# A change to a kernel

A Trainium2 kernel in raw Bass. Each change is traced through the code before it is run; then its result is given, and at the end why.

## The inputs

From the reference program:

~~~python
kernel_name = 'mk_macaron_d2_jaxref_r8_fcd4b0'
~~~

The reference program's inputs, by name, type and shape:

~~~text
L0_attn_x: float32 [16, 256, 128]
L0_attn_Wq: float32 [256, 128]
L0_attn_bq: float32 [256]
L0_attn_Wk: float32 [256, 128]
L0_attn_bk: float32 [256]
L0_attn_Wv: float32 [128, 128]
L0_attn_bv: float32 [128]
L0_attn_Wo: float32 [128, 128]
L0_attn_bo: float32 [128]
L0_attn_head_norm_w: float32 [16, 8]
L0_attn_lq1: float32 [16, 8]
L0_attn_lk1: float32 [16, 8]
L0_attn_lq2: float32 [16, 8]
L0_attn_lk2: float32 [16, 8]
L0_ffn_router_w: float32 [8, 128]
L0_ffn_experts_bias: float32 [8]
L0_ffn_w1: float32 [8, 128, 256]
L0_ffn_w3: float32 [8, 128, 256]
L0_ffn_w2: float32 [8, 256, 128]
L0_ffn_sw1: float32 [1, 128, 256]
L0_ffn_sw3: float32 [1, 128, 256]
L0_ffn_sw2: float32 [1, 256, 128]
L1_attn_q_w: float32 [128, 128]
L1_attn_k_w: float32 [128, 128]
L1_attn_v_w: float32 [128, 128]
L1_attn_o_w: float32 [128, 128]
L1_attn_cs_w1: float32 [32, 128]
L1_attn_cs_b1: float32 [32]
L1_attn_cs_w2: float32 [16, 32]
L1_attn_cs_b2: float32 [16]
L1_attn_decay_params: float32 [16, 8]
L1_ffn_ln_gamma: float32 [128]
L1_ffn_ln_beta: float32 [128]
L1_ffn_fc1_q: int32 [128, 512]
L1_ffn_fc1_scales: float32 [1, 512]
L1_ffn_fc1_bias: float32 [512]
L1_ffn_fc2_q: int32 [512, 128]
L1_ffn_fc2_scales: float32 [4, 128]
L1_ffn_fc2_bias: float32 [128]
~~~

## The kernel

This version passes the check below. Parts that the changes do not touch are left out, as marked.

~~~python
from contextlib import ExitStack
import numpy as np
import concourse.bass as bass
from concourse import mybir
F32 = mybir.dt.float32
F32R = mybir.dt.float32r
F16 = mybir.dt.float16
BF16 = mybir.dt.bfloat16
I32 = mybir.dt.int32
ALU = mybir.AluOpType
ACT = mybir.ActivationFunctionType
AX = mybir.AxisListType
P = 128
TG = 4
GN = TG * P
# ... lines 16 to 18 left out
SLOT = 256
SLOTS = 39
ROW = 2 * P + 4
# ... lines 22 to 26 left out
        self.engine, self.sem, self.n = engine, sem, 0
# ... lines 28 to 32 left out
class Names:
# ... lines 34 to 40 left out
    def sem(self, name):
        sem = self.nc.alloc_semaphore(f"{self.prefix}_{name}")
        self.sems.append(sem)
        return sem
    def sb(self, name, shape, dt):
        return self.ctx.enter_context(self.nc.sbuf_tensor(f"{self.prefix}_{name}", shape, dt))
    def ps(self, name, shape, dt):
        return self.ctx.enter_context(self.nc.psum_tensor(f"{self.prefix}_{name}", shape, dt))
# ... lines 49 to 55 left out
        self.engine, self.sem, self.per_round = engine, sem, per_round
    def begin(self, g):
        self.g, self.k = g, 0
    def __call__(self, instruction, apart=None):
# ... lines 60 to 68 left out
class ExpertWeights:
    def __init__(self, nc, ctx, w, tiles):
        self.w = w
        D, E = w["router_T"].shape
        NE, H = E + 1, w["w1"].shape[2]
        NC = H // P
        nm = Names(nc, ctx, "exp")
        self.up_hi = nm.sb("up_hi", [P, NE, 2, H], F16)
        self.up_lo = nm.sb("up_lo", [P, NE, 2, H], F16)
        self.down_hi = nm.sb("down_hi", [P, NE, NC, P], F16)
        self.down_lo = nm.sb("down_lo", [P, NE, NC, P], F16)
# ... lines 80 to 98 left out
        self.before = nm.sb("before", [P, P], F32)
# ... lines 100 to 102 left out
        self.xs = nc.dram_tensor("exp_xs", [rows, ROW], F16, kind="Internal").ap()
# ... lines 104 to 106 left out
    def load_consts(self, sp):
        w, E = self.w, self.region.shape[1]
        sp.dma_start(self.router[:], w["router_T"]).then_inc(self.consts_in, 16)
        sp.dma_start(self.rbias[:], w["router_bias"].broadcast_to([P, E])).then_inc(self.consts_in, 16)
        sp.dma_start(self.before[:], w["earlier"]).then_inc(self.consts_in, 16)
        sp.dma_start(self.region[:], w["region"].broadcast_to([P, E])).then_inc(self.consts_in, 16)
        sp.dma_start(self.slot_row[:], w["slot_row"].broadcast_to([P, SLOTS])).then_inc(self.consts_in, 16)
# ... lines 114 to 116 left out
def sorted_moe(nc, tag, x, ident, neghalf, made, ew, first_layer, fetched_here, x_in=None, later=None, deq=None, ahead=0):
# ... lines 118 to 120 left out
    H = ew.up_hi.shape[3]
    NC = H // P
    NT = x.shape[1] - TG
    NG = NT // TG
# ... lines 125 to 133 left out
    def tiles_of(b):
        return slice(BATCHES[b][0] * TG, BATCHES[b][1] * TG)
# ... lines 136 to 145 left out
    with ExitStack() as ctx:
        nm = Names(nc, ctx, tag)
        if first_layer:
            up = nm.sb("up", [P, NE, 2, H], F32)
            down = nm.sb("down", [P, NE, NC, P], F32)
# ... lines 151 to 201 left out
        if deq:
            w1 = nm.sb("w1", list(deq.hi1.shape), F32)
            w1g = nm.sb("w1g", list(deq.hi1.shape), F32)
# ... lines 205 to 268 left out
        def _(sp):
            if first_layer:
# ... lines 271 to 274 left out
                sp.dma_start(down[:, 0:E], w["w2"].rearrange("e (c p) d -> p e c d", p=P)).then_inc(down_in, 16)
                sp.dma_start(down[:, E], w["sw2"][0].rearrange("(c p) d -> p c d", p=P)).then_inc(down_in, 16)
            if later:
                later.load(sp)
            if first_layer:
                sp.wait_ge(zeroed, 2)
                spare = ew.xs[E * REGION:E * REGION + P * PAD]
                sp.dma_start(spare.rearrange("(p r) d -> p (r d)", p=P), ew.zeros[:]).then_inc(spare_in, 16)
            def fetch_rows(s):
# ... lines 284 to 287 left out
                sp.dma_start(xg[:, s % XR], ew.xs[bass.ds(row, SLOT)].rearrange("(j p) d -> p j d", p=P)).then_inc(row_in[s % XR], 16)
# ... lines 289 to 301 left out
        def _(pool):
# ... lines 303 to 306 left out
            def scatter(g):
# ... lines 308 to 311 left out
                for t in range(g * TG, (g + 1) * TG):
                    for k in range(2):
                        nc.gpsimd.indirect_dma_start(
                            out=ew.xs, out_offset=bass.IndirectOffsetOnAxis(ap=rows[:, k, t:t + 1], axis=0),
                            in_=xh_of(g)[:, t - g * TG], in_offset=None).then_inc(scattered, 16)
            def pads():
                pool.wait_ge(pads_ready, 1)
                for k, unit in enumerate((PAD, 1)):
                    nc.gpsimd.indirect_dma_start(
                        out=ew.xs.rearrange("(n r) d -> n (r d)", r=unit),
# ... lines 322 to 349 left out
        def _(a):
# ... lines 351 to 370 left out
            def shared_act(g):
                for c in range(NC):
                    n = g * NC + c
# ... lines 374 to 377 left out
            def shared_high(g):
                for c in range(NC):
                    n = g * NC + c
                    a.wait_ge(s_h, n + 1)
                    if n >= HR:
                        a.wait_ge(s_done, (n - HR) // NC + 1)
# ... lines 384 to 436 left out
        def _(dve):
            step = Steps(dve, dve_own, 0)
            step.begin(0)
            def statistics(g):
# ... lines 441 to 444 left out
                step(last, made)
                for t in range(g * TG, (g + 1) * TG):
                    last = nc.vector.bn_aggr(mv[:, t], stats[:, t])
                step(last)
                nc.vector.tensor_scalar(var[:, g * TG:(g + 1) * TG], mv[:, g * TG:(g + 1) * TG, 1], LN_EPS, None,
                                        ALU.add).then_inc(var_ready, 1)
            def shift_of(g):
                dve.wait_ge(rstd_ready, g - ahead + 1)
                tiles = slice(g * TG, (g + 1) * TG)
                nc.vector.scalar_tensor_tensor(shift[:, tiles], mv[:, tiles, 0], -1.0, rstd[:, tiles], ALU.mult,
                                               ALU.mult).then_inc(shift_ready, 1)
            def low(g):
                dve.wait_ge(xn_hi, g - ahead + 1)
                rows_of = xh_of(g)
                nc.vector.tensor_tensor(rows_of[:, :, P:2 * P], xn[:, g % 2], rows_of[:, :, 0:P], ALU.subtract).then_inc(xn_lo, 1)
            def first_of_equals(k, values, b):
                n = size_of(b)
                flat = "p t e -> p (t e)"
                step(nc.vector.tensor_reduce(top[:, k, 0:n], values[:, 0:n], op=ALU.max, axis=AX.X))
                step(nc.vector.tensor_tensor(equal[:, 0:n], values[:, 0:n], top[:, k, 0:n].unsqueeze(2).broadcast_to([P, n, E]), ALU.is_equal))
                step(nc.vector.tensor_tensor_scan(count[:, 0:n].rearrange(flat), going[:, 0:n].rearrange(flat), equal[:, 0:n].rearrange(flat),
                                                  0.0, ALU.mult, ALU.add))
                step(nc.vector.scalar_tensor_tensor(chosen[:, k, 0:n], count[:, 0:n], 1.0, equal[:, 0:n], ALU.is_equal, ALU.mult))
            def route(b):
                n, tiles = size_of(b), tiles_of(b)
                dve.wait_ge(logits_in_psum, BATCHES[b][1] - ahead)
                step(nc.vector.tensor_tensor(logits[:, 0:n], r_ps[:, tiles], ew.rbias[:].unsqueeze(1).broadcast_to([P, n, E]), ALU.add))
                first_of_equals(0, logits, b)
                step(nc.vector.scalar_tensor_tensor(rest[:, 0:n], chosen[:, 0, 0:n], LAST, logits[:, 0:n], ALU.mult, ALU.add))
                first_of_equals(1, rest, b)
                nc.vector.tensor_tensor(either[:, b, 0:n], chosen[:, 0, 0:n], chosen[:, 1, 0:n], ALU.add).then_inc(either_ready, 1)
                nc.vector.tensor_tensor(gap[:, tiles], top[:, 0, 0:n], top[:, 1, 0:n], ALU.subtract).then_inc(gap_ready, 1)
                step(nc.vector.tensor_tensor(rest[:, 0:n], chosen[:, 0, 0:n], ew.region[:].unsqueeze(1).broadcast_to([P, n, E]), ALU.mult))
                words = xh_of(BATCHES[b][0], n // TG)[:, :, 2 * P:].bitcast(F32)
                nc.vector.tensor_reduce(words[:, :, 0], rest[:, 0:n], op=ALU.add, axis=AX.X)
            def place_rows(b):
                n, tiles = size_of(b), tiles_of(b)
                dve.wait_ge(ranks_in_psum, b + 1)
                step(nc.vector.tensor_tensor(base[:, 0:n], c_ps[:, b % 2, 0:n], run[:].unsqueeze(1).broadcast_to([P, n, E]), ALU.add))
                nc.vector.tensor_tensor(placed[:, :, 0:n], chosen[:, :, 0:n], base[:, 0:n].unsqueeze(1).broadcast_to([P, 2, n, E]), ALU.mult)
                step(nc.vector.tensor_tensor(run[:], run[:], c_ps[:, b % 2, n], ALU.add))
                with nc.allow_low_precision(reason="whole numbers below 2**24"):
                    nc.vector.tensor_reduce(rows[:, :, tiles], placed[:, :, 0:n], op=ALU.add, axis=AX.X).then_inc(rows_ready, 1)
            def make_pads():
                step(nc.vector.tensor_tensor(ends[:], run[:], ew.pad_of[:, 0:E], ALU.mult))
                step(nc.vector.tensor_reduce(end[:], ends[:], op=ALU.add, axis=AX.X))
                place, spare = ew.pad_of[:, E:E + 1], ew.pad_of[:, E + 1:E + 2]
                nc.vector.tensor_tensor(one_row[:], end[:], place, ALU.add)
                step(nc.vector.tensor_scalar(end_up[:], end[:], float(PAD - 1), None, ALU.add))
                step(nc.vector.tensor_scalar(end_up[:], end_up[:], PAD.bit_length() - 1, None, ALU.logical_shift_right))
                nc.vector.tensor_tensor(pad_rows[:, 0:1], end_up[:], place, ALU.add)
                nc.vector.tensor_tensor(to_spare[:], spare, one_row[:], ALU.subtract)
                step(nc.vector.tensor_scalar(covered[:], end_up[:], float(PAD), None, ALU.mult))
                step(nc.vector.tensor_tensor(covered[:], one_row[:], covered[:], ALU.is_ge))
                step(nc.vector.tensor_tensor(to_spare[:], to_spare[:], covered[:], ALU.mult))
                nc.vector.tensor_tensor(pad_rows[:, 1:2], one_row[:], to_spare[:], ALU.add).then_inc(pads_ready, 1)
            def make_tables():
                slot_no = ew.slot_row[:].unsqueeze(2).broadcast_to([P, SLOTS, E])
                step(nc.vector.tensor_tensor(n_of[:], run[:], ew.region[:], ALU.subtract))
                nslots = NT * P // SLOT
                step(nc.vector.tensor_tensor(filled[:], n_of[:].unsqueeze(2).broadcast_to([P, E, nslots]),
                                             ew.slot_row[:, 0:nslots].unsqueeze(1).broadcast_to([P, E, nslots]), ALU.is_gt))
                step(nc.vector.tensor_reduce(slots_of[:], filled[:], op=ALU.add, axis=AX.X))
                step(nc.vector.tensor_scalar(slots_of[:], slots_of[:], float(SLOT), None, ALU.mult))
                nc.vector.tensor_scalar(jump[:], slots_of[:], -1.0, float(REGION), ALU.mult, ALU.add)
                step(nc.vector.tensor_tensor_scan(upto[:], all_one[:], slots_of[:], 0.0, ALU.mult, ALU.add))
                step(nc.vector.tensor_tensor(passed[:], slot_no, upto[:].unsqueeze(1).broadcast_to([P, SLOTS, E]), ALU.is_ge))
                with nc.allow_low_precision(reason="whole numbers below 2**24"):
                    nc.vector.tensor_reduce(expert_tab[:], passed[:], op=ALU.add, axis=AX.X)
                step(nc.vector.tensor_tensor(moved[:], passed[:], jump[:].unsqueeze(1).broadcast_to([P, SLOTS, E]), ALU.mult))
                step(nc.vector.tensor_reduce(slot_at[:], moved[:], op=ALU.add, axis=AX.X))
                step(nc.vector.tensor_tensor(slot_at[:], slot_at[:], ew.slot_row[:], ALU.add))
                step(nc.vector.tensor_scalar(own_region[:], expert_tab[:], float(REGION), None, ALU.mult))
                nc.vector.tensor_copy(row_tab[:], slot_at[:]).then_inc(tables_ready, 1)
            def gates():
                dve.wait_ge(tgap_ready, 1)
                nc.vector.tensor_scalar(gate[:, 0, 0:NT], tgap[:], 0.25, 0.25, ALU.mult, ALU.add)
                step(nc.vector.tensor_scalar(gate[:, 1, 0:NT], tgap[:], -0.25, 0.25, ALU.mult, ALU.add))
            def split_low(e, n):
                dve.wait_ge(up_hi_done, n + 1)
                nc.vector.tensor_tensor(ew.up_lo[:, e], up[:, e], ew.up_hi[:, e], ALU.subtract).then_inc(up_split, 1)
            def split_down(part):
                dve.wait_ge(down_in, 32)
                step(nc.vector.tensor_copy(ew.down_hi[:, part], down[:, part]))
                nc.vector.tensor_tensor(ew.down_lo[:, part], down[:, part], ew.down_hi[:, part], ALU.subtract).then_inc(down_split, 1)
            def shared_h(g):
                for c in range(NC):
                    n = g * NC + c
# ... lines 533 to 536 left out
                    nc.vector.tensor_tensor(h[:, c], act[:, c], u_ps[:, c], ALU.mult).then_inc(s_h, 1)
            def shared_low(g):
                for c in range(NC):
                    n = g * NC + c
                    dve.wait_ge(s_hi, n + 1)
                    if n >= HR:
                        dve.wait_ge(s_done, (n - HR) // NC + 1)
                    nc.vector.tensor_tensor(h_lo[:, n % HR], h[:, c], h_hi[:, n % HR], ALU.subtract).then_inc(s_lo, 1)
            def shared_add(g):
# ... lines 546 to 551 stand in the diff
                nc.vector.scalar_tensor_tensor(w1[:], q1[:], -128.0, s1[:], ALU.add, ALU.mult).then_inc(w1_ready, 1)
                dve.wait_ge(w1_ready, 1)
                nc.vector.tensor_scalar(w1g[:], w1[:], cols[:, 0:1], None, ALU.mult).then_inc(deq_own, 1)
# ... lines 555 to 561 stand in the diff
                nc.vector.tensor_tensor(deq.lo1[:], w1g[:], deq.hi1[:].bitcast(F32), ALU.subtract)
            def keep_gT(s):
                dve.wait_ge(gT_in_psum, s + 1)
                if s >= 2:
                    dve.wait_ge(u_ready, s - 1)
                nc.vector.tensor_copy(xgT[:, s % 2].rearrange("p a n -> p (a n)"), t_ps[:, s % 2, 0:2 * SLOT]).then_inc(gT_ready, 1)
            def address(s):
                words = xg[:, s % XR, :, 2 * P:].bitcast(F32)
                step(nc.vector.scalar_tensor_tensor(place[:, s % 2], words[:, :, 0], own_region[:, s:s + 1], words[:, :, 1],
                                                    ALU.not_equal, ALU.add))
                nc.vector.tensor_tensor(dest[:, s], place[:, s % 2], ew.own_row[:, s], ALU.min).then_inc(dest_ready, 1)
            def slot_low(s):
# ... lines 574 to 576 left out
                nc.vector.tensor_tensor(h_lo[:, s % HR], h[:, s % 2], h_hi[:, s % HR], ALU.subtract).then_inc(lo_ready, 1)
# ... lines 578 to 610 left out
            if first_layer:
# ... lines 612 to 614 left out
                nc.vector.tensor_copy(pad_words[:, :, P + 1], ew.pad_of[:, E + 2:E + 3].broadcast_to([P, PAD])).then_inc(zeroed, 1)
                nc.vector.tensor_copy(ew.earlier[:], ew.before[:])
                nc.vector.tensor_copy(ew.ident_h[:], ident[:])
                step(nc.vector.tensor_copy(ew.router_hi[:], ew.router[:]))
                nc.vector.tensor_tensor(ew.router_lo[:], ew.router[:], ew.router_hi[:], ALU.subtract).then_inc(router_split, 1)
# ... lines 620 to 626 left out
            for g in range(0 if ahead else NG + 3):
# ... lines 628 to 648 left out
                if first_layer and g == 1:
                    split_down(slice(E, NE))
                if first_layer and g == NG:
                    split_down(slice(0, E))
            if deq:
# ... lines 654 to 682 left out
        def _(pe):
# ... lines 684 to 692 left out
            def router_product(g):
# ... lines 694 to 696 left out
                for t in range(TG):
                    cols = slice(t * P, (t + 1) * P)
                    out = r_ps[:, g * TG + t]
                    parts = [(0, ew.router_hi), (0, ew.router_lo), (1, ew.router_hi)]
                    for i, (part, r) in enumerate(parts):
                        last = nc.tensor.matmul(out, xT[:, g, part, cols], r[:], start=(i == 0), stop=(i == 2))
                last.then_inc(logits_in_psum, 1)
            def ranks(b):
# ... lines 705 to 709 left out
                nc.tensor.matmul(c_ps[:, b % 2, 0:n + 1].rearrange(flat), ew.earlier[:], either[:, b, 0:n + 1].rearrange(flat),
                                 start=True, stop=False, skip_group_check=True)
                for d in range(1, n + 1):
                    last = nc.tensor.matmul(c_ps[:, b % 2, d:n + 1].rearrange(flat), ew.ones[:], either[:, b, 0:n + 1 - d].rearrange(flat),
                                            start=False, stop=(d == n), skip_group_check=True)
                last.then_inc(ranks_in_psum, 1)
            def shared_up(g):
                for c in range(NC):
                    n = g * NC + c
                    for which, ps, done in ((0, g_ps, s_g), (1, u_ps, s_u)):
                        if n >= 2:
                            pe.wait_ge(s_act if which == 0 else s_h, n - 1)
                        cols = slice(c * P, (c + 1) * P)
                        for i, (wt, part) in enumerate(((ew.up_hi, 0), (ew.up_hi, 1), (ew.up_lo, 0))):
                            last = nc.tensor.matmul(ps[:, c], wt[:, E, which, cols], xT[:, g, part], start=(i == 0), stop=(i == 2))
                        last.then_inc(done, 1)
            def shared_down(g):
                pe.wait_ge(s_lo, (g + 1) * NC)
                if g >= 1:
                    pe.wait_ge(s_added, g)
                for t in range(TG):
                    n = 0
                    cols = slice(t * P, (t + 1) * P)
                    for c in range(NC):
                        k = (g * NC + c) % HR
                        for hp, wp in ((h_hi, ew.down_hi), (h_hi, ew.down_lo), (h_lo, ew.down_hi)):
                            last = nc.tensor.matmul(o_ps[:, 0, cols], hp[:, k, cols], wp[:, E, c],
                                                    start=(n == 0), stop=(n == 3 * NC - 1))
# ... lines 738 to 751 left out
            def expert_up(s):
                e = experts[s]
                pe.wait_ge(gT_ready, s + 1)
                for which, ps, done in ((0, g_ps, g_ready), (1, u_ps, u_ready)):
                    if s >= 2:
                        pe.wait_ge(act_ready if which == 0 else h_ready, s - 1)
                    for c in range(NC):
# ... lines 759 to 765 left out
            def expert_down(s):
# ... lines 767 to 770 left out
                for j in range(J):
                    n = 0
                    for c in range(NC):
                        cols = slice(c * SLOT + j * P, c * SLOT + (j + 1) * P)
                        for hp, wp in ((h_hi, ew.down_hi), (h_hi, ew.down_lo), (h_lo, ew.down_hi)):
                            rhs = wp[:, bass.ds(e, 1), c].rearrange("p a d -> p (a d)")
                            last = nc.tensor.matmul(o_ps[:, s % 2, j * P:(j + 1) * P], hp[:, s % HR, cols], rhs,
                                                    start=(n == 0), stop=(n == 3 * NC - 1))
# ... lines 779 to 814 left out
            if deq:
                pe.wait_ge(w1_ready, 1)
                for c in range(deq.NC):
                    last = nc.tensor.matmul(o_ps[:, 1, c:c + 1], w1[:, c * P:(c + 1) * P], later.cols[:, 1:2], start=True, stop=True)
# ... lines 819 to 831 left out
class DiffWeights:
    def __init__(self, nc, ctx, w):
        self.w = w
        nm = Names(nc, ctx, "later")
        D, QKV = w["wqkv"].shape
        HD = w["rope_cos"].shape[2]
# ... lines 838 to 847 left out
    def load(self, sp):
        w = self.w
        sp.dma_start(self.wqkv[:], w["wqkv"]).then_inc(self.diff_in, 16)
        sp.dma_start(self.qkv_bias[:], w["qkv_bias"].broadcast_to(self.qkv_bias.shape)).then_inc(self.diff_in, 16)
        sp.dma_start(self.diff_wo[:], w["wo_T"]).then_inc(self.diff_in, 16)
        sp.dma_start(self.wo_bias[:], w["wo_bias"].broadcast_to([P, P])).then_inc(self.diff_in, 16)
# ... lines 854 to 857 left out
        sp.dma_start(self.lam_in[:], w["lam"].unsqueeze(0).broadcast_to(self.lam_in.shape)).then_inc(self.diff_in, 16)
    DIFF_LOADS = 9 * 16
class LastWeights:
    def __init__(self, nc, ctx, w):
# ... lines 862 to 864 left out
        nm = Names(nc, ctx, "last")
# ... lines 866 to 869 left out
        self.cols = nm.sb("cols", [P, 2 + F // P], F32)
        self.bias2 = nm.sb("bias2", [P, P], F32)
# ... lines 872 to 879 left out
    def load(self, sp):
        w = self.w
        sp.dma_start(self.q1[:], w["fc1_q"]).then_inc(self.ffn_in, 16)
        sp.dma_start(self.s1[:], w["fc1_scales"].broadcast_to(self.s1.shape)).then_inc(self.ffn_in, 16)
        sp.dma_start(self.q2[:], w["fc2_q"].rearrange("(c p) d -> p c d", p=P)).then_inc(self.ffn_in, 16)
        sp.dma_start(self.s2[:], w["fc2_scales"].unsqueeze(0).broadcast_to(self.s2.shape)).then_inc(self.ffn_in, 16)
        sp.dma_start(self.cols[:], w["ffn1_cols"]).then_inc(self.ffn_in, 16)
        sp.dma_start(self.bias2[:], w["fc2_bias"].broadcast_to([P, P])).then_inc(self.ffn_in, 16)
# ... lines 888 to 893 left out
        sp.dma_start(self.lin_wo[:], w["wo_f"].rearrange("f p n -> p f n")).then_inc(self.lin_in, 16)
    FFN_LOADS, LIN_LOADS = 6 * 16, 7 * 16
class Dequantized:
    def __init__(self, nc, ctx, later):
        F = later.q1.shape[1]
        nm = Names(nc, ctx, "deq")
        self.NC = F // P
        self.hi1 = nm.sb("fc1_hi", [P, F], F32R)
# ... lines 902 to 908 stand in the diff
    YG = 4
    with ExitStack() as ctx:
        nm = Names(nc, ctx, tag)
        stats = nm.sb("stats", [P, TG, 6], F32)
        mv = nm.sb("mv", [P, 2, TG, 2], F32)
        var = nm.sb("var", [P, 2, TG], F32)
        r0 = nm.sb("r0", [P, 2, TG], F32)
        r1 = nm.sb("r1", [P, 2, TG], F32)
# ... lines 917 to 923 left out
        y = nm.sb("y", [P, 2, NC, GN], F32)
        if ew:
            yg = nm.sb("yg", [P, YG, TG, 2, P], F32)
        y_ps = nm.ps("y_ps", [P, NC, GN], F32)
        z_ps = nm.ps("z_ps", [P, 2, GN], F32)
# ... lines 929 to 936 left out
        r1_ready = nm.sem("r1_ready")
        r01_ready = nm.sem("r01_ready")
        hn_ready = nm.sem("hn_ready")
        hT_in_psum = nm.sem("hT_in_psum")
        hT_hi_ready = nm.sem("hT_hi_ready")
        hT_ready = nm.sem("hT_ready")
        y_in_psum = nm.sem("y_in_psum")
        y_ready = nm.sem("y_ready")
# ... lines 945 to 951 stand in the diff
        block = ctx.enter_context(nc.Block())
        @block.sync
        def _(sp):
            if ew:
                for g in range(ADDED, NG):
                    if g - ADDED >= YG:
                        sp.wait_ge(second_added, TG * (g - ADDED - YG + 1))
                    sp.dma_start(yg[:, g % YG], ew.results[:, g * TG:(g + 1) * TG]).then_inc(fetched[g % YG], 16)
            if out_tiles is None:
                return
            for g in range(NG):
                sp.wait_ge(z_added, g + 1)
                tiles = slice(g * TG, (g + 1) * TG)
                sp.dma_start(out_tiles[:, tiles], x[:, tiles]).then_inc(stored, 16)
            sp.wait_ge(stored, 16 * NG)
        @block.gpsimd
        def _(pool):
            def scale_0(g):
                pool.wait_ge(var_ready, g + 1)
                nc.gpsimd.tensor_tensor(r0[:, g % 2], var[:, g % 2], neghalf[:, 0:TG], ALU.pow).then_inc(r0_ready, 1)
# ... lines 972 to 993 stand in the diff
                a.wait_ge(hT_in_psum, g + 1)
                if g >= 2:
                    a.wait_ge(y_in_psum, (g - 1) * NC)
                nc.scalar.activation(hT_hi[:, g % 2], t_ps[:], ACT.Copy).then_inc(hT_hi_ready, 1)
            def silu(g, c):
                a.wait_ge(y_in_psum, g * NC + c + 1)
                if c == 0 and g >= 2:
                    a.wait_ge(z_ready, g - 1)
                nc.scalar.activation(y[:, g % 2, c], y_ps[:, c], ACT.Silu, bias=w.bias1[:, c:c + 1]).then_inc(y_ready, 1)
            def keep_x(g):
# ... lines 1004 to 1008 left out
                last.then_inc(x_kept, 1)
            high(0)
            keep_x(0)
            for g in range(NG):
                for c in range(NC):
# ... lines 1014 to 1019 left out
        def _(dve):
# ... lines 1021 to 1043 left out
            def scales(g):
# ... lines 1045 to 1047 left out
                if g >= 2:
                    dve.wait_ge(x_kept, g - 1)
# ... lines 1050 to 1058 left out
            def normalise(g):
                dve.wait_ge(r01_ready, g + 1)
                if g >= 1:
                    dve.wait_ge(hT_in_psum, g)
                for t in range(TG):
                    last = nc.vector.tensor_scalar(hn[:, t], x[:, g * TG + t], mv[:, g % 2, t, 0:1], r01[:, g % 2, t:t + 1],
                                                   ALU.subtract, ALU.mult)
                last.then_inc(hn_ready, 1)
            def low(g):
                dve.wait_ge(hT_hi_ready, g + 1)
# ... lines 1069 to 1075 stand in the diff
            statistics(0)
            add_results(1)
            scales(0)
            statistics(1)
            both_scales(0)
            normalise(0)
            scales(1)
            low(0)
# ... lines 1084 to 1104 left out
        def _(pe):
# ... lines 1106 to 1112 left out
            def up(g, c):
                if c == 0:
                    pe.wait_ge(hT_ready, g + 1)
                if g >= 1:
                    pe.wait_ge(y_ready, (g - 1) * NC + c + 1)
                parts = [(w.hi1, hT_hi), (w.hi1, hT_lo), (w.lo1, hT_hi)]
                for i, (wt, ht) in enumerate(parts):
                    last = nc.tensor.matmul(y_ps[:, c], wt[:, c * P:(c + 1) * P], ht[:, g % 2], start=(i == 0), stop=(i == 2))
                last.then_inc(y_in_psum, 1)
            def down(g):
# ... lines 1123 to 1132 stand in the diff
                for c in range(NC):
                    up(g, c)
                    if c == 1 and g + 1 < NG:
                        transpose_h(g + 1)
                if g >= 1:
                    down(g - 1)
            down(NG - 1)
def diff_attention(nc, tag, x, ident, neghalf, made, later, ew, routed):
    HEADS, HD = 16, 8
# ... lines 1142 to 1155 left out
    PACK = 32
    RMS_EPS = 1e-6
    with ExitStack() as ctx:
        nm = Names(nc, ctx, tag)
        qkv_bias, wo_bias, head_w, lam_in = later.qkv_bias, later.wo_bias, later.head_w, later.lam_in
        rope_cos, rope_sin = later.rope_cos, later.rope_sin
# ... lines 1162 to 1308 left out
        def _(sp):
            sp.wait_ge(packs_ready, 6)
            def turn(A, B, C, D, par):
# ... lines 1312 to 1315 left out
                for half in range(2):
# ... lines 1317 to 1319 left out
                    for r in range(4):
                        rows, ch = slice(32 * r, 32 * r + 32), slice(4 * half, 4 * half + 4)
# ... lines 1322 to 1333 left out
        def _(pool):
# ... lines 1335 to 1337 left out
            def rms_of(b, half, j):
                if j == 0:
                    pool.wait_ge(ms_ready, b * 2 + half + 1)
                heads = slice(8 * half, 8 * half + 8)
                nc.gpsimd.tensor_tensor(rms[:, j, heads], ms[:, j, heads], neghalf[:, 0:8], ALU.pow).then_inc(rms_ready, 1)
            def keep_v(b, par):
# ... lines 1344 to 1346 left out
                nc.gpsimd.tensor_tensor(v[:, par, :, :, 0:HD], v_new[:],
                                        branch[:].unsqueeze(1).unsqueeze(3).broadcast_to([P, 2, HEADS, HD]), ALU.mult).then_inc(v_ready, 1)
# ... lines 1349 to 1352 left out
            def scatter(g, i):
# ... lines 1354 to 1357 left out
                nc.gpsimd.indirect_dma_start(
                    out=ew.xs, out_offset=bass.IndirectOffsetOnAxis(ap=ew.rows[:, k, g * TG + t:g * TG + t + 1], axis=0),
                    in_=ew.xh[:, g % 2, t], in_offset=None).then_inc(scattered[g % 2], 16)
            def turn(A, B, C, D, par):
                norms, routes, sends, sends_on = groups(D)
                for u in range(STEPS):
# ... lines 1364 to 1376 left out
                    if A is not None:
                        if u == 14:
                            wait_apart(pool, pack_hi, A * 4 + 4, made)
                            nc.gpsimd.memset(q_pack[:, par, :, :, 3 * HD], 0.0)
                            for j in range(2):
                                last = nc.gpsimd.tensor_tensor(q_pack[:, par, j, :, HD:2 * HD], rot[:, j, 0:MAPS],
                                                               q_pack[:, par, j, :, 0:HD], ALU.subtract)
# ... lines 1384 to 1405 left out
        def _(a):
            def zeros(n):
                return neghalf[:, 0:1].broadcast_to([P, n])
# ... lines 1409 to 1417 left out
            def turn(A, B, C, D, par):
                norms, routes, sends, sends_on = groups(D)
                for u in range(STEPS):
# ... lines 1421 to 1453 left out
                    if A is not None:
# ... lines 1455 to 1469 left out
                        if u in (12, 13):
# ... lines 1471 to 1479 left out
                            src = rot[:, j, 0:MAPS].unsqueeze(2).broadcast_to([P, MAPS, 2, HD])
                            dst = q_pack[:, par, j].rearrange("p m (r d) -> p m r d", d=2 * HD)[:, :, :, 0:HD]
                            nc.scalar.activation(dst, src, ACT.Copy).then_inc(pack_hi, 1)
                            src = rot[:, j, MAPS:].unsqueeze(2).broadcast_to([P, MAPS, 2, HD])
# ... lines 1484 to 1507 left out
        def _(dve):
# ... lines 1509 to 1523 left out
            dve.wait_ge(later.diff_in, later.DIFF_LOADS)
            once(nc.vector.tensor_copy(wqkv_hi[:], later.wqkv[:]))
            nc.vector.tensor_tensor(wqkv_lo[:], later.wqkv[:], wqkv_hi[:].bitcast(F32), ALU.subtract)
            def prepare_bias():
# ... lines 1528 to 1531 left out
                nc.vector.tensor_tensor(bias_rows[LO:2 * LO], qkv_bias[LO:2 * LO], bias_rows[LO:2 * LO].bitcast(F32),
                                        ALU.subtract).then_inc(prepared, 1)
# ... lines 1534 to 1539 left out
            def prepare_branch():
                nc.vector.tensor_copy(ident_bf[:], ident[:])
                nc.vector.tensor_copy(mask[:], later.causal[:].unsqueeze(1).broadcast_to([P, 4, P]))
                nc.vector.tensor_scalar(wo[:], later.diff_wo[:], head_w[:, 0:1], 1.0 - LAMBDA_INIT, ALU.mult, ALU.mult)
                once(nc.vector.tensor_copy(wo_rows[:], wo_bias[0:2 * LO]))
                nc.vector.tensor_tensor(wo_rows[LO:2 * LO], wo_bias[LO:2 * LO], wo_rows[LO:2 * LO].bitcast(F32), ALU.subtract)
# ... lines 1546 to 1551 left out
                once(nc.vector.tensor_tensor(branch[:], lam_exp[:, 1], lam_exp[:, 0], ALU.subtract))
# ... lines 1553 to 1567 left out
            def weigh(b, half):
# ... lines 1569 to 1572 left out
                cols = m_ps[:].rearrange("p j (h w) -> p (j h) w", w=2 * PACK)[:, :, HD + 1:2 * PACK - HD - 1]
                om = cols.rearrange("p a (r c) -> p a r c", r=2)[:, :, :, 0:HD]
                nc.vector.tensor_tensor(weighted[:, half].rearrange("p j h r d -> p (j h) r d"), om,
                                        inv[:].rearrange("p j (h r) -> p (j h) r", r=2).unsqueeze(3).broadcast_to([P, HEADS, 2, HD]),
                                        ALU.mult).then_inc(o_weighted, 1)
            def combine(b, half):
                dve.wait_ge(o_weighted, b * 2 + half + 1)
                heads = slice(8 * half, 8 * half + 8)
# ... lines 1581 to 1586 left out
            def rotate(A, j):
# ... lines 1588 to 1596 left out
                nc.vector.tensor_tensor(cos, qk, rope_cos[:, j].unsqueeze(1).unsqueeze(1).broadcast_to([P, 2, MAPS, HD]), ALU.mult)
                for lo, hi in ((0, hf), (hf, 0)):
                    last = nc.vector.tensor_tensor(sin[:, :, :, lo:lo + hf], qk[:, :, :, hi:hi + hf],
                                                   rope_sin[:, j, lo:lo + hf].unsqueeze(1).unsqueeze(1).broadcast_to([P, 2, MAPS, hf]), ALU.mult)
# ... lines 1601 to 1603 left out
            def norm_part(g, u):
# ... lines 1605 to 1619 left out
                if u == 10:
                    dve.wait_ge(n_hi, g + 1)
                    nc.vector.tensor_copy(n_words[:, g % 2, :, 1], ew.pair_row[:, g * TG:(g + 1) * TG])
                    nc.vector.tensor_tensor(ew.xh[:, g % 2, :, P:2 * P], n_xn[:], ew.xh[:, g % 2, :, 0:P], ALU.subtract).then_inc(n_lo, 1)
# ... lines 1624 to 1626 left out
            def equals(k, values):
                own.settle()
                own.mark(nc.vector.tensor_tensor(equal[:], values[:], top[:, k].unsqueeze(2).broadcast_to([P, TG, E]), ALU.is_equal))
# ... lines 1630 to 1636 left out
            def route_part(g, u):
                tiles = slice(g * TG, (g + 1) * TG)
                if u == 3:
                    dve.wait_ge(logits_in_psum, g + 1)
                    last = nc.vector.tensor_tensor(logits[:], r_ps, ew.rbias[:].unsqueeze(1).broadcast_to([P, TG, E]), ALU.add)
# ... lines 1642 to 1658 left out
                if u == 12:
                    own.settle()
                    nc.vector.tensor_tensor(either[:, 0:TG], chosen[:, 0], chosen[:, 1], ALU.add).then_inc(either_ready, 1)
                    nc.vector.tensor_tensor(ew.gap[:, tiles], top[:, 0], top[:, 1], ALU.subtract)
                    own.mark(nc.vector.tensor_tensor(rest[:], chosen[:, 0], ew.region[:].unsqueeze(1).broadcast_to([P, TG, E]), ALU.mult))
                if u == 14:
                    dve.wait_ge(ranks_in_psum, g + 1)
                    own.mark(nc.vector.tensor_tensor(base[:], c_ps[:, 0:TG], ew.run[:].unsqueeze(1).broadcast_to([P, TG, E]), ALU.add))
# ... lines 1667 to 1669 left out
                if u == 15:
# ... lines 1671 to 1673 left out
                    own.mark(nc.vector.tensor_tensor(placed[:], chosen[:], base[:].unsqueeze(1).broadcast_to([P, 2, TG, E]), ALU.mult))
# ... lines 1675 to 1678 left out
            def turn(A, B, C, D, par):
                norms, routes, sends, sends_on = groups(D)
                for u in range(STEPS):
# ... lines 1682 to 1694 left out
                    if D is not None:
                        if u == 11:
                            dve.wait_ge(rms_ready, D * 4 + 4)
                            nc.vector.tensor_tensor(on[:].rearrange("p j h d -> p (j h) d"), o[:].rearrange("p j h d -> p (j h) d"),
                                                    rms[:].rearrange("p j h -> p (j h)").unsqueeze(2).broadcast_to([P, 2 * HEADS, HD]),
# ... lines 1700 to 1705 left out
                    if A is not None:
                        if u == 20:
                            statistics(A + 1)
                        if u == 0:
                            dve.wait_ge(rstd_ready, A + 1)
                            for j in range(2):
                                last = nc.vector.tensor_scalar(xn[:, j], x[:, A * 2 + j], mv[:, j, 0:1], rstd[:, j:j + 1],
                                                               ALU.subtract, ALU.mult)
# ... lines 1714 to 1716 left out
                        if u == 3:
                            dve.wait_ge(xT_hi_ready, A + 1)
                            nc.vector.tensor_tensor(xT_lo[:], m_ps[:, 0, 0:S], xT_hi[:].bitcast(F32),
                                                    ALU.subtract).then_inc(xT_ready, 1)
# ... lines 1721 to 1726 left out
                        if u == 14:
                            dve.wait_ge(pack_hi, A * 4 + 4)
                            for j in range(2):
                                last = nc.vector.tensor_tensor(k_pack[:, j, :, 2 * HD:3 * HD], rot[:, j, MAPS:],
                                                               k_pack[:, j, :, 0:HD], ALU.subtract)
                            last.then_inc(pack_lo, 1)
                    if D is not None:
# ... lines 1734 to 1737 left out
                        if u == 16:
                            dve.wait_ge(y_in_psum, D + 1)
                            xs = x[:, bass.ds(D * 2, 2)]
                            nc.vector.tensor_tensor(xs, xs, m_ps[:, 1, 0:S].rearrange("p (j d) -> p j d", d=P),
# ... lines 1742 to 1749 left out
        def _(pe):
            def scores(B, u, par):
# ... lines 1752 to 1762 left out
                if j:
                    nc.tensor.matmul(out.rearrange("p (m k) -> p m k", k=P)[:, 1::2], ident_bf[:], mask[:, 0:2], start=True, stop=False,
                                     skip_group_check=True)
                else:
                    nc.tensor.matmul(out, ident_bf[:], mask[:].rearrange("p a b -> p (a b)"), start=True, stop=False,
                                     skip_group_check=True)
                wd = 512 // n
                for i in range(n):
                    c, r = divmod(m0 + i, 4)
                    last = nc.tensor.matmul(out[:, i * wd:(i + 1) * wd], qT[:, par, c, j * P:(j + 1) * P],
                                            k_one[:, par, r, c, 0:wd], start=False, stop=True, skip_group_check=True)
# ... lines 1774 to 1789 left out
            def values(b, pair, par):
# ... lines 1791 to 1799 left out
                for part in ((1,) if key else (1, 0)):
                    for w in (u, u + 1):
                        _, m0, n = unit(w)
                        pr = prob[:, w % RING].rearrange("p (m q) -> p m q", m=n)
                        for i in range(n):
# ... lines 1805 to 1807 left out
                            last = nc.tensor.matmul(ot_ps[32 * r:32 * r + 32, c // 2, col:col + P],
                                                    v[:, par, key, (m0 + i) // 2], src,
                                                    start=bool(key) and c % 2 == 0, stop=not key, skip_group_check=True)
# ... lines 1811 to 1824 left out
            def router_product(g):
                pe.wait_ge(n_xT_ready, g + 1)
                for t in range(TG):
                    cols = slice(t * P, (t + 1) * P)
                    for i, (part, w) in enumerate(((0, ew.router_hi), (0, ew.router_lo), (1, ew.router_hi))):
                        last = nc.tensor.matmul(r_ps[:, t], ew.xT[:, g, part, cols], w[:], start=(i == 0), stop=(i == 2))
                last.then_inc(logits_in_psum, 1)
            def ranks(g):
                pe.wait_ge(either_ready, g + 1)
                flat = "p t e -> p (t e)"
                nc.tensor.matmul(c_ps.rearrange(flat), ew.earlier[:], either[:].rearrange(flat), start=True, stop=False, skip_group_check=True)
                for d in range(1, TG + 1):
                    last = nc.tensor.matmul(c_ps[:, d:].rearrange(flat), ew.ones[:], either[:, 0:TG + 1 - d].rearrange(flat),
                                            start=False, stop=(d == TG), skip_group_check=True)
# ... lines 1839 to 1977 left out
def linear_attention(nc, tag, x, ident, neghalf, made, later):
    NF = later.lin_wo.shape[1]
    CS = later.lin_c.shape[1]
    NG = x.shape[1] // TG - 1
# ... lines 1982 to 1987 left out
    with ExitStack() as ctx:
        nm = Names(nc, ctx, tag)
        w_in, c_in, wo, cs2, b1, rows = later.lin_w, later.lin_c, later.lin_wo, later.lin_cs2, later.lin_b1, later.lin_rows
# ... lines 1991 to 2080 left out
        def _(a):
            a.wait_ge(later.lin_in, later.LIN_LOADS)
# ... lines 2083 to 2140 left out
        def _(dve):
# ... lines 2142 to 2157 left out
            def low(g, b):
                dve.wait_ge(xT_hi_ready, g + 1)
                nc.vector.tensor_tensor(xT_lo[:, b], tkq_ps[:], xT_hi[:, b].bitcast(F32), ALU.subtract).then_inc(xT_ready, 1)
# ... lines 2161 to 2167 left out
            dve.wait_ge(later.lin_in, later.LIN_LOADS)
            once(nc.vector.tensor_copy(w_hi[:], w_in[:]))
            once(nc.vector.tensor_tensor(w_lo[:], w_in[:], w_hi[:].bitcast(F32), ALU.subtract))
            once(nc.vector.tensor_copy(c_hi[:], c_in[:]))
            once(nc.vector.tensor_tensor(c_lo[:], c_in[:], c_hi[:].bitcast(F32), ALU.subtract))
# ... lines 2173 to 2198 left out
            def add_out(g, b):
                dve.wait_ge(y_used, (g + 1) * NF)
                xs = x[:, bass.ds(g * TG, TG)].rearrange("p t d -> p (t d)")
                nc.vector.tensor_tensor(xs, xs, o_ps[:, b], ALU.add).then_inc(x_added, 1)
# ... lines 2203 to 2224 left out
        def _(pe):
# ... lines 2226 to 2252 left out
            def output(g, b, f):
# ... lines 2254 to 2256 left out
                for t in range(TG):
                    last = nc.tensor.matmul(o_ps[:, b, t * P:(t + 1) * P], y[:, f % RING, t * P:(t + 1) * P], wo[:, f],
                                            start=(f == 0 and t == 0), stop=(f == NF - 1), skip_group_check=True)
# ... lines 2260 to 2285 left out
def build(nc, phases, x_d, const, ins, out_d):
    T = x_d.shape[0] * x_d.shape[1] // P
    NG = T // TG
    with ExitStack() as ctx:
        nm = Names(nc, ctx, "all")
# ... lines 2291 to 2297 left out
        later = DiffWeights(nc, ctx, ins)
        experts = ExpertWeights(nc, ctx, ins, T)
        x_in = [nm.sem(f"x_in{q}") for q in range(4)]
        with nc.Block() as block:
            @block.sync
            def _(sp):
                sp.dma_start(ident[:], const["ident"]).then_inc(experts.consts_in, 16)
                for q in range(4):
                    tiles = slice(q * T // 4, (q + 1) * T // 4)
# ... lines 2307 to 2324 left out
        last = LastWeights(nc, ctx, ins)
# ... lines 2326 to 2393 left out
def program(nc, arrays, phases="abcdef"):
    ins = {k: nc.dram_tensor(f"in_{k}", v.shape, mybir.dt.from_np(v.dtype), kind="ExternalInput").ap()
# ... lines 2396 to 2406 left out
~~~

## The check

Each version is built for the chip and then run in the instruction-level simulator with its race detector on. The run must end, and the outputs must be finite and agree with the reference within bounds. A version can fail by a data race, a semaphore race, a deadlock, NaN or inf, wrong values, a read of memory that it has not written, or a refusal by the build. The simulator fills memory that was never written with NaN and refuses most reads of bytes that still belong to an earlier tile.

## Change 1, to the kernel above

~~~diff
--- before.py
+++ after.py
@@ -546,6 +546,16 @@
                 dve.wait_ge(s_done, g + 1)
                 xs = x[:, g * TG:(g + 1) * TG].rearrange("p t d -> p (t d)")
                 nc.vector.scalar_tensor_tensor(xs, o_ps[:, 0], 0.5, xs, ALU.mult, ALU.add).then_inc(s_added, 1)
+            def split_bias():
+                deq_sum = [slice(32 * i, 32 * i + 32) for i in range(4)]
+                nc.vector.memset(deq.share[0:96], 1.0 / 32)
+                nc.vector.memset(deq.share[deq_sum[3]], 0.0)
+                step(nc.vector.tensor_copy(deq.bias2[:], later.bias2[:]))
+                step(nc.vector.tensor_tensor(deq.left[:, 0], later.bias2[:], deq.bias2[:], ALU.subtract))
+                step(nc.vector.tensor_copy(deq.bias2[deq_sum[1]], deq.left[deq_sum[1], 0]))
+                step(nc.vector.tensor_copy(deq.bias2[deq_sum[2]], deq.left[deq_sum[2], 0]))
+                step(nc.vector.tensor_tensor(deq.left[deq_sum[2], 1], deq.left[deq_sum[2], 0], deq.bias2[deq_sum[2]], ALU.subtract))
+                step(nc.vector.tensor_copy(deq.bias2[deq_sum[2]], deq.left[deq_sum[2], 1]))
             def dequantize():
                 q1, q2, s1, s2, cols = later.q1, later.q2, later.s1, later.s2, later.cols
                 dve.wait_ge(later.ffn_in, later.FFN_LOADS)
@@ -555,7 +565,7 @@
                 nc.vector.scalar_tensor_tensor(deq.w2[:], q2[:], -128.0, s2[:], ALU.add, ALU.mult)
                 dve.wait_ge(deq_own, 1)
                 nc.vector.tensor_copy(deq.hi1[:], w1g[:]).then_inc(deq_own, 1)
-                nc.vector.tensor_scalar(later.bias2[:], later.bias2[:], 0.25, None, ALU.mult)
+                split_bias()
                 dve.wait_ge(bias1_in_psum, 1)
                 nc.vector.tensor_tensor(deq.bias1[:], o_ps[:, 1, 0:deq.NC], cols[:, 2:2 + deq.NC], ALU.add).then_inc(bias1_ready, 1)
                 dve.wait_ge(deq_own, 2)
@@ -902,7 +912,9 @@
         self.lo1 = nm.sb("fc1_lo", [P, F], F32R)
         self.w2 = nm.sb("w2", [P, self.NC, P], F32)
         self.bias1 = nm.sb("bias1", [P, self.NC], F32)
-        self.bias2 = later.bias2
+        self.bias2 = nm.sb("bias2", [P, P], BF16)
+        self.share = nm.sb("share", [P, P], BF16)
+        self.left = nm.sb("left", [P, 2, P], F32)
 def quantized_ffn(nc, tag, x, ident, neghalf, made, w, out_tiles=None, stored=None, ew=None):
     NC = w.NC
     NG = x.shape[1] // TG - 1
@@ -945,7 +957,6 @@
         z_ready = nm.sem("z_ready")
         z_added = nm.sem("z_added")
         x_kept = nm.sem("x_kept")
-        x_biased = nm.sem("x_biased")
         fetched = [nm.sem(f"fetched{i}") for i in range(YG)]
         first_added = nm.sem("first_added")
         second_added = nm.sem("second_added")
@@ -972,22 +983,13 @@
             def scale_1(g):
                 pool.wait_ge(v1_ready, g + 1)
                 nc.gpsimd.tensor_tensor(r1[:, g % 2], v1[:], neghalf[:, 0:TG], ALU.pow).then_inc(r1_ready, 1)
-            def add_bias(g):
-                pool.wait_ge(x_kept, g + 1)
-                xs = x[:, g * TG:(g + 1) * TG]
-                nc.gpsimd.tensor_tensor(xs, xs, w.bias2[:].unsqueeze(1).broadcast_to([P, TG, P]),
-                                        ALU.add).then_inc(x_biased, 1)
             scale_0(0)
             scale_1(0)
             scale_0(1)
             scale_1(1)
-            add_bias(0)
-            for g in range(NG):
-                if g + 2 < NG:
-                    scale_0(g + 2)
-                    scale_1(g + 2)
-                if g + 1 < NG:
-                    add_bias(g + 1)
+            for g in range(2, NG):
+                scale_0(g)
+                scale_1(g)
         @block.scalar
         def _(a):
             def high(g):
@@ -1069,7 +1071,7 @@
                 nc.vector.tensor_tensor(hT_lo[:, g % 2], t_ps[:], hT_hi[:, g % 2].bitcast(F32), ALU.subtract).then_inc(hT_ready, 1)
             def add_z(g):
                 dve.wait_ge(z_ready, g + 1)
-                dve.wait_ge(x_biased, g + 1)
+                dve.wait_ge(x_kept, g + 1)
                 xs = x[:, g * TG:(g + 1) * TG].rearrange("p t d -> p (t d)")
                 nc.vector.scalar_tensor_tensor(xs, z_ps[:, g % 2], 0.25, xs, ALU.mult, ALU.add).then_inc(z_added, 1)
             add_results(0)
@@ -1123,10 +1125,13 @@
                 pe.wait_ge(y_ready, (g + 1) * NC)
                 if g >= 2:
                     pe.wait_ge(z_added, g - 1)
+                nc.tensor.matmul(z_ps[:, g % 2].rearrange("p (t d) -> p t d", d=P), w.share[:],
+                                 w.bias2[:].unsqueeze(1).broadcast_to([P, TG, P]), start=True, stop=False, skip_group_check=True)
                 for t in range(TG):
                     cols = slice(t * P, (t + 1) * P)
                     for c in range(NC):
-                        last = nc.tensor.matmul(z_ps[:, g % 2, cols], y[:, g % 2, c, cols], w.w2[:, c], start=(c == 0), stop=(c == NC - 1))
+                        last = nc.tensor.matmul(z_ps[:, g % 2, cols], y[:, g % 2, c, cols], w.w2[:, c],
+                                                start=False, stop=(c == NC - 1), skip_group_check=True)
                 last.then_inc(z_ready, 1)
             transpose_h(0)
             for g in range(NG):
~~~

### Trace

1. The diff, hunk by hunk.
 - `split_bias()` is new on VectorE in `sorted_moe`. It writes `deq.share`, `deq.bias2` and `deq.left`, and reads `later.bias2`.
 - `dequantize` calls it where `later.bias2` was scaled by 0.25 in place.
 - `Dequantized`: `bias2` stops being an alias and becomes BF16 [128,128]. `share` BF16 [128,128] and `left` F32 [128,2,128] are new.
 - `quantized_ffn`: semaphore `x_biased` goes. On GpSimd `add_bias` goes, and `scale_0`/`scale_1` run for g = 2..NG-1 with nothing between.
 - `add_z` waits on `x_kept` instead of `x_biased`.
 - `down` gains one matmul `share` x `bias2` into `z_ps[:, g % 2]` with `start=True`; the others become `start=False`.

2. Who writes the new operands? `memset(deq.share[0:96], 1.0 / 32)` and `memset(deq.share[deq_sum[3]], 0.0)` cover rows 0..95 and 96..127, so all 128. `tensor_copy(deq.bias2[:], later.bias2[:])` fills all 128 rows of `bias2`. `left[:, 0]` is filled whole; `left[:, 1]` only on rows 64..95, and only those rows are read. `later.bias2` comes from a load counted in `ffn_in`, and `dequantize` waits for `FFN_LOADS` = 96 = 6 x 16, the six loads printed. No unwritten byte is read.

3. Does the sum give the bias? Rows 0..31 of `bias2` hold hi = bf16(b). Rows 32..63 hold mid = bf16(b - hi). Rows 64..95 first hold mid; then `left[64:96, 1]` = (b - hi) - mid, and bf16 of that replaces them. Rows 96..127 keep hi but meet weight 0. Every output row is (32 hi + 32 mid + 32 lo)/32, which is b to about 24 bits. 1/32 is exact in bf16. `add_z` multiplies `z_ps` by 0.25 and adds x, so x gains 0.25 b + 0.25 z, as the in-place 0.25 scaling followed by `add_bias` gave. The scale agrees.

4. Same-engine hazards in `split_bias`: the Trainium skill's VectorE page says that the DRAIN does not make a same-engine read-after-write safe. Each dependent pair here goes through `step(...)`: hi copy, residue, the two partial copies, second residue, last copy. The two memsets touch disjoint rows, and nothing in the function reads them. `Steps` has its body left out, but it is the form used for other chains on this engine. The two-input subtractions start at partition 0 with 0 and at 64 with 64, so no mixed quadrants arise. Outputs are F32 or plain casts, without reductions into a low dtype.

5. Does PE see these bytes in order? `share` and `bias2` are written in the `sorted_moe` block and read in the `quantized_ffn` block, like `deq.lo1`, whose last subtraction carries no increment. The order is the end of one block before the next; the line that builds that boundary is left out.

6. The new matmul. lhsT is [128,128] bf16; rhs is [128,4,128] with step 0 over t, 512 columns; the output is [128,4,128] fp32, 2048 bytes, one bank. That meets the one-bank limit. Do the `start` flags accumulate rightly? The first matmul clears the bank's bits and sets all 512 columns on all four quadrants. Then t=0, c=0 up to t=3, c=NC-1, all `start=False`, add onto set bits. No later `start=True` falls in that bank within the turn.

7. Reuse of `z_ps`. The new matmul stands after `if g >= 2: pe.wait_ge(z_added, g - 1)`. At g=2 it waits for 1, so `add_z(0)` has read bank 0; at g=3 it waits for 2. At the last g it waits for NG-2, and bank (NG-1)%2 was last read by `add_z(NG-3)`, increment NG-2. `last.then_inc(z_ready, 1)` stays on the final matmul, and PE matmuls complete in order. Closed.

8. `add_z` and x. The removed chain was `x_kept` to `add_bias` to `x_biased` to `add_z`. Now `dve.wait_ge(x_kept, g + 1)` is direct: g=0 waits 1, the last waits NG, and ScalarE increments once per `keep_x`. No GpSimd instruction touches x any more. The ScalarE writer is still ordered before the add.

9. The removed block also carried `pool.wait_ge(x_kept, g + 1)`. Before, `add_bias(0)` stood ahead of `scale_0(2)`, and `add_bias(g)` ahead of `scale_0(g + 2)`. Now `scale_0(2)` waits only for `var_ready` 3 and overwrites `r0[:, 0]`. Who may still read `r0[:, 0]`? VectorE uses it in `scales(0)` and `both_scales(0)`; the printed prelude puts both before any `statistics(2)`, but the bodies are left out. ScalarE's `keep_x(0)` might read it as a scale; those lines, 1004 to 1008, are left out.

10. If `keep_x` reads `r0`, is it closed? `scales(g)` has `dve.wait_ge(x_kept, g - 1)` for g >= 2, so `scales(2)` follows `keep_x(0)`. That covers `scale_1(2)` through `v1_ready`, but `var_ready` 3 comes from `statistics(2)`, which may precede `scales(2)`. Whether `statistics` waits on `x_kept`, and where the loop puts it, is left out. The suspicion stays open: a race is possible, not shown.

11. `r1`: `scale_1(g)` waits `v1_ready` g+1, and its VectorE consumer in turn g-2 is in the queue earlier by the prelude's pattern. No cycle arises on GpSimd: it lost waits and gained none, and PE and VectorE gained no new producer.

12. Space: `bias2` 256, `share` 256 and `left` 1024 bytes make 1536 bytes per partition. The total cannot be formed.

13. Weighing: arithmetic, flags, operands and counts close. The riskiest new access is `scale_0(g)` writing `r0[:, g % 2]` without the former `x_kept` wait. The nearest printed guard is the `x_kept` wait in `scales`, which covers it only if it is ordered ahead of `var_ready`. Printed lines show no certain fault, so a pass is forecast, with a data race as the main alternative.

Verdict before the run: it passes the check (chance of passing: 60 in 100).

### Result

The version passed the check.

## Why change 1 passed

A near version failed with a data race:

~~~text
RaceCondition: Single-core race (core 0)
WRITE(deq_share) without proper synchronization with prior op WRITE(deq_share) which is DVE instruction #1769, but this WRITE is only synchronized with DVE instructions through #1766.
Prior Instruction I-21481 : DVE Memset out=[dt.bfloat16@deq_share_set:[[128, 128], [1, 128]]] mode=Const constant=15616 
Current Instruction I-21482 : DVE Memset out=[dt.uint32@deq_share_set+6144:[[64, 32], [1, 64]]] mode=Const constant=0 
~~~

From that version to this one:

~~~diff
--- before.py
+++ after.py
@@ -549,5 +549,5 @@
             def split_bias():
                 deq_sum = [slice(32 * i, 32 * i + 32) for i in range(4)]
-                nc.vector.memset(deq.share[:], 1.0 / 32)
+                nc.vector.memset(deq.share[0:96], 1.0 / 32)
                 nc.vector.memset(deq.share[deq_sum[3]], 0.0)
                 step(nc.vector.tensor_copy(deq.bias2[:], later.bias2[:]))
~~~

The place that could most easily have broken is the pair of adjacent fills of `deq.share`. They are two VectorE memsets in a row, and the first is not wrapped in `step(...)`, so no semaphore orders them. They are safe only because their rows do not meet: `nc.vector.memset(deq.share[0:96], 1.0 / 32)` writes rows 0 to 95 and `nc.vector.memset(deq.share[deq_sum[3]], 0.0)` writes rows 96 to 127.

The near version wrote `deq.share[:]` first, so rows 96 to 127 were written twice. Its message names exactly that pair: the Memset I-21481 over 128 partitions of `deq_share_set`, then I-21482, 32 partitions at offset +6144 (96 rows of 64 uint32 words), "only synchronized with DVE instructions through #1766" while the prior write is #1769. The changed line removes the overlap.

The rule that decides, taken from the message, is that two VectorE writes to the same bytes need a wait or an explicit drain between them. The VectorE page's warning on unsynchronised instructions concerns a read after a write, and states nothing for two writes.

The dependent chain on `bias2` and `left` passes through `step(...)`, and the accumulation opens with one `start=True` over the full bank, so those also hold.

The trace in hindsight. The forecast was right. Step 4 decided it with "The two memsets touch disjoint rows", which is the line the near version lacked; step 13 nevertheless named `r0[:, g % 2]` as the riskiest access instead.

Step 4 also holds in "Each dependent pair here goes through": the memsets themselves are not wrapped, but being disjoint they are not a dependent pair and need no wait. 

Steps 5, 9 and 10 rested on left-out lines. The pass settles the `r0` doubt for the simulator's race detector, and the block boundary likewise; the chip was not run.

To carry over. When a constant operand is filled by several unsynchronised memsets on one engine, check that the bytes they write are disjoint; an overlapping overwrite in program order is reported as a race without a wait or an explicit drain between.
